# A change to a kernel

A Trainium2 kernel in raw Bass. Each change is traced through the code before it is run; then its result is given, and at the end why.

## The inputs

The reference program's inputs, by name, type and shape:

~~~text
x: float32 [3327, 256]
adj: float32 [3327, 3327]
L0_gnn_W1: float32 [256, 64]
L0_gnn_W2: float32 [64, 64]
L0_gnn_W3: float32 [256, 64]
L0_gnn_U1: float32 [2, 256, 256]
L0_gnn_U2: float32 [2, 256, 256]
L0_gnn_U3: float32 [2, 256, 256]
L0_gnn_gamma: float32 [256]
L0_gnn_beta: float32 [256]
L2_gnn_W: float32 [256]
L3_gnn_weight: float32 [256, 256]
L3_gnn_bias: float32 [256]
~~~

## The kernel

This version passes the check below. Parts that the changes do not touch are left out, as marked.

~~~python
from contextlib import ExitStack
import concourse.bass as bass
from concourse import mybir
F32, F16, I32 = mybir.dt.float32, mybir.dt.float16, mybir.dt.int32
ALU = mybir.AluOpType
ACT = mybir.ActivationFunctionType
AX = mybir.AxisListType
P = 128
N = 3327
T = (N + P - 1) // P
NP = T * P
D = 256
DK = 64
HALF = T // 2
CH = HALF * P
LC = 512
NLC = (NP + LC - 1) // LC
STEPS = 2
LN_EPS = 1e-5
P_NUC = 0.9
SCALE_A = 256.0
SCALE_P = 4096.0
SCALE_U = 64.0
T_LOW, T_HIGH = 2.5e-5, 1.1
HALVINGS = (3, 5)
AHEAD = (14.0, 30.0)
T_START = (1e-3, 2.5e-4)
SEG = (13, 26)
SORTED = (24, 72)
EXACT = 42
HALF_ULP = 1.001 * 2.0 ** -24
SLACK = 1.002
BIG = 1e5
def graph_kernel(nc, x, adj_t, adj_n, W1, W2, W3, U1, U2, U3, gamma, beta, wl2, wl3, bias, out):
    ctx = ExitStack()
    with ctx:
        def sb(name, shape, dt=F32):
            return ctx.enter_context(nc.sbuf_tensor(name, shape, dt))
        def sem(name):
            return ctx.enter_context(nc.semaphore(name))
        def dram(name, shape, dt):
            return nc.dram_tensor(name, shape, dt, kind="Internal").ap()
# ... lines 43 to 46 left out
        da_h = dram("da_h", [T, P, 2, CH], F16)
        da_l = dram("da_l", [T, P, 2, CH], F16)
        m0h = sb("m0h", [P, T, D + 2], F16)
        m0l = sb("m0l", [P, T, D], F16)
        wide = sb("wide", [P, 4 * T * D // 2])
        fbh = wide[:, 0:T * D].bitcast(F16).rearrange("p (t c) -> p t c", t=T)
        fbl = wide[:, T * D:2 * T * D].bitcast(F16).rearrange("p (t c) -> p t c", t=T)
        xr = wide[:, 0:T * D].rearrange("p (t c) -> p t c", t=T)
        yr = wide[:, T * D:2 * T * D].rearrange("p (t c) -> p t c", t=T)
        csum = xr[:, :, D // 2:D]
        m1 = wide[:, T * D:2 * T * D].bitcast(F16).rearrange("p (s t c) -> p s t c", s=2, t=T)
        q_s = sb("q_s", [P, NP], F16)
        k_h = sb("k_h", [P, NP], F16)
        k_l = sb("k_l", [P, NP], F16)
        e = sb("e", [P, NP])
        xt_h = e[:, :].bitcast(F16).rearrange("p (d n) -> p d n", d=2)
        pb = sb("pb", [P, 2, NP], F16)
        xt_l = pb
        win = pb[:, :, :].rearrange("p s n -> p (s n)").bitcast(F32)
        mask = pb[:, 0, :].rearrange("p (b c) -> p b c", b=2)
        pt = sb("pt", [P, 2, T, P], F16)
        a32 = sb("a32", [P, 2, CH])
        a_h = sb("a_h", [P, 2, CH], F16)
        a_l = sb("a_l", [P, 2, CH], F16)
        dump = sb("dump", [P, NP], F16)
        u_h = sb("u_h", [P, 12, D], F16)
        u_l = sb("u_l", [P, 12, D], F16)
        ut = sb("ut", [P, 3, 2, 4, P], F16)
        r6h = sb("r6h", [P, 6 * D], F16)
        r6l = sb("r6l", [P, 6 * D], F16)
        r2h, r2l = r6h[:, 3 * D:6 * D], r6l[:, 3 * D:6 * D]
# ... lines 78 to 120 left out
        def psum(name, cols=LC):
            return ctx.enter_context(nc.psum_tensor(name, [P, cols], F32))
# ... lines 123 to 130 left out
        consts_made = sem("consts_made")
        wq_hi, wq_split, u_hi, u_lo = sem("wq_hi"), sem("wq_split"), sem("u_hi"), sem("u_lo")
        var_ready, std_ready = sem("var_ready"), sem("std_ready")
        relu_ready, m0_hi, m0_lo = sem("relu_ready"), sem("m0_hi"), sem("m0_lo")
        h_out = sem("h_out")
        m0_in = sem("m0_in")
        xt_ready, xt_hi, xt_lo = sem("xt_ready"), sem("xt_hi"), sem("xt_lo")
        tp_ready, tp_taken = sem("tp_ready"), sem("tp_taken")
        pt_made = sem("pt_made")
        prj_ready, prj_taken = sem("prj_ready"), sem("prj_taken")
        logit_ready, logit_taken = sem("logit_ready"), sem("logit_taken")
        negmax_ready, exp_done = sem("negmax_ready"), sem("exp_done")
        flag_ready, flags_summed = sem("flag_ready"), sem("flags_summed")
        kept_ready, ph_done, pl_done = sem("kept_ready"), sem("ph_done"), sem("pl_done")
        attn_ready, attn_taken = sem("attn_ready"), sem("attn_taken")
        a_in = [sem("a_in0"), sem("a_in1")]
        a_out = [sem("a_out0"), sem("a_out1")]
        halves_in = [sem("halves_in0"), sem("halves_in1")]
        hi_done, lo_done, col_done = sem("hi_done"), sem("lo_done"), sem("col_done")
        chunk_used = sem("chunk_used")
        s_taken = sem("s_taken")
        fb_made = sem("fb_made")
        xa_out = sem("xa_out")
        h_in, y_made, y_out = sem("h_in"), sem("y_made"), sem("y_out")
        r6_in, z_ready = sem("r6_in"), sem("z_ready")
        cnt_taken, root_ready = sem("cnt_taken"), sem("root_ready")
        op_made = sem("op_made")
        g_ready, g_made = sem("g_ready"), sem("g_made")
        row_made, row_out = sem("row_made"), sem("row_out")
        def wait(eng, s, v):
            if not (isinstance(v, int) and v <= 0):
                eng.wait_ge(s, v)
        def dma_wait(sp, s, v):
            wait(sp, s, v)
            if not isinstance(v, int):
                sp.sem_inc(sp_steps, 1)
        def chunk(pass_no, i, b):
            return 2 * T * pass_no + 2 * i + b
        def split_no(pass_no, i, b):
            return chunk(pass_no - (1 if pass_no > 1 else 0), i, b)
        PG = (2 * T + 7) // 8
        UG = 3
        def group(s, i, g, operands=False):
            if s == 0:
                return PG * i + g
            return PG * T + (PG + UG) * i + (PG if operands else 0) + g
        LAST_GROUP = PG * T + (PG + UG) * T
        def rows(d, i):
            return d[bass.ts(i, P), :]
        def tiles(d):
            return d.rearrange("(t p) c -> p t c", p=P)
        wst = e[:, 0:5 * P]
        w3_s = dump[:, 0:4 * D].bitcast(F32).rearrange("p (d c) -> p d c", d=2)
        ust = pt[:, :, :, :].rearrange("p s t c -> p (s t c)").bitcast(F32)[:, 0:12 * D]
        block = ctx.enter_context(nc.Block())
        @block.sync
        def _(sp):
            def load_a(pass_no, i, b):
                g = split_no(pass_no, i, b)
                src = adj_n if pass_no == 4 else adj_t
                dma_wait(sp, hi_done, g - 1)
                dma_wait(sp, lo_done, g - 1)
                if pass_no == 0:
                    dma_wait(sp, col_done, g - 1)
                elif pass_no == 2 and isinstance(i, int) and i == 0:
                    dma_wait(sp, col_done, 2 * T)
                sp.dma_start(a32[:, b, :], src[i, :, b, :]).then_inc(a_in[b], 16)
            sp.dma_start(xr, tiles(x)).then_inc(x_in, 16)
            w5 = wst.rearrange("p (a c) -> p a c", a=5)
            for dup in range(2):
                half = slice(dup * DK, (dup + 1) * DK)
                sp.dma_start(w5[:, 0:2, half], W1.rearrange("(d p) c -> p d c", p=P)).then_inc(w_in, 16)
                sp.dma_start(w5[:, 2:4, half], W3.rearrange("(d p) c -> p d c", p=P)).then_inc(w_in, 16)
                sp.dma_start(w5[0:DK, 4, half], W2).then_inc(w_in, 16)
                sp.dma_start(w5[DK:P, 4, half], W2).then_inc(w_in, 16)
            for dst, src in ((gam, gamma), (bet, beta), (w2r, wl2), (bia, bias)):
                sp.dma_start(dst[:, :], src.partition_broadcast(P)).then_inc(w_in, 16)
            sp.dma_start(w3_s[:, :, :], wl3.rearrange("(d p) c -> p d c", p=P)).then_inc(w_in, 16)
            for s in range(STEPS):
                for n, U in enumerate((U1, U2, U3)):
                    first = (3 * s + n) * 2 * D
                    sp.dma_start(ust[:, first:first + 2 * D].rearrange("p (d c) -> p d c", d=2),
                                 U[s].rearrange("(d p) c -> p d c", p=P)).then_inc(u_in, 16)
            for b in range(2):
                load_a(0, 0, b)
            dma_wait(sp, m0_lo, 1)
            sp.dma_start(tiles(d_h), xr).then_inc(h_out, 16)
# ... lines 218 to 220 left out
            def halves_out(i):
                for b in range(2):
                    dma_wait(sp, hi_done, chunk(0, i, b) + 1)
                    dma_wait(sp, lo_done, chunk(0, i, b) + 1)
                    sp.dma_start(da_h[i, :, b, :], a_h[:, b, :]).then_inc(a_out[b], 16)
                    sp.dma_start(da_l[i, :, b, :], a_l[:, b, :]).then_inc(a_out[b], 16)
            def load_halves(i):
                for b in range(2):
                    dma_wait(sp, chunk_used, chunk(1, i, b) - 1)
                    sp.dma_start(a_h[:, b, :], da_h[i, :, b, :]).then_inc(halves_in[b], 16)
                    sp.dma_start(a_l[:, b, :], da_l[i, :, b, :]).then_inc(halves_in[b], 16)
            def attention_rows_out(i):
                dma_wait(sp, attn_taken, i + 1)
                sp.dma_start(rows(dx_h, i), r2h[:, 2 * D:3 * D]).then_inc(xa_out, 16)
                sp.dma_start(rows(dx_l, i), r2l[:, 2 * D:3 * D]).then_inc(xa_out, 16)
            def next_chunks(s, i):
                last = isinstance(i, int) and i == T - 1
                for b in range(2):
                    load_a(s + 1 if last else s, 0 if last else i + 1, b)
            def step0(i):
                if not (isinstance(i, int) and i == T - 1):
                    next_chunks(0, i)
                halves_out(i)
                if not (isinstance(i, int) and i == 0):
                    attention_rows_out(i - 1)
            step0(0)
            step0(1)
            with sp.Fori(2, T - 1) as i:
                step0(i)
            step0(T - 1)
# ... lines 251 to 258 left out
            def hidden_in(i):
                dma_wait(sp, y_made, i)
                sp.dma_start(stage[:, 0, 0:D], rows(d_h, i)).then_inc(h_in, 16)
            def operands_before(i):
                dma_wait(sp, z_ready, i)
                sp.dma_start(r6h[:, 0:2 * D], fbh[:, i, :]).then_inc(r6_in, 16)
                sp.dma_start(r6l[:, 0:2 * D], fbl[:, i, :]).then_inc(r6_in, 16)
                sp.dma_start(r6h[:, 2 * D:3 * D], m0h[:, i, 0:D]).then_inc(r6_in, 16)
                sp.dma_start(r6l[:, 2 * D:3 * D], m0l[:, i, :]).then_inc(r6_in, 16)
            def y_rows_out(i):
                dma_wait(sp, y_made, i + 1)
                sp.dma_start(rows(d_y, i), stage[:, 1, 0:D]).then_inc(y_out, 16)
            def step1(i):
                first, last = (isinstance(i, int) and i == n for n in (0, T - 1))
                if first:
                    dma_wait(sp, fb_made, 1)
                    dma_wait(sp, m0_in, 32)
                else:
                    hidden_in(i - 1)
                if last:
                    for b in range(2):
                        load_a(2, 0, b)
                else:
                    load_halves(i + 1)
                operands_before(i)
                if not first:
                    y_rows_out(i - 1)
            step1(0)
            step1(1)
            with sp.Fori(2, T - 1) as i:
                step1(i)
            step1(T - 1)
            hidden_in(T - 1)
            y_rows_out(T - 1)
            dma_wait(sp, y_out, 16 * T)
            sp.dma_start(xr, tiles(x)).then_inc(x_in, 16)
            sp.dma_start(yr, tiles(d_y)).then_inc(x_in, 16)
            def result_out(i):
                dma_wait(sp, row_made, i + 1)
                sp.dma_start(rows(out, i), xr[:, i, :]).then_inc(row_out, 16)
            for pass_no in (2, 3, 4):
                def layer(i, pass_no=pass_no):
                    if not (pass_no == 4 and isinstance(i, int) and i == T - 1):
                        next_chunks(pass_no, i)
                    if not (isinstance(i, int) and i == 0):
                        if pass_no == 4:
                            result_out(i - 1)
                layer(0)
                layer(1)
                with sp.Fori(2, T - 1) as i:
                    layer(i)
                layer(T - 1)
            result_out(T - 1)
            dma_wait(sp, row_out, 16 * T)
        @block.gpsimd
        def _(pool):
            pool.memset(ident[:, :], 0.0)
            pool.memset(unit[:, :], 0.0)
            pool.memset(m0h[:, :, D:D + 2], 1.0)
            pool.memset(flag[:, :], 0.0)
            pool.memset(all_ones[:, :], 1.0)
            pool.memset(pen[:, :], 0.0)
            pool.memset(eps[:, :], LN_EPS)
            pool.drain()
            pool.affine_select(out=unit[:, :], in_=unit[:, :], compare_op=ALU.not_equal, fill=1.0,
                               base=0, pattern=[[-1, P]], channel_multiplier=1)
            pool.affine_select(out=ident[:, :], in_=ident[:, :], compare_op=ALU.not_equal, fill=SCALE_A,
                               base=0, pattern=[[-1, P]], channel_multiplier=1).then_inc(consts_made, 1)
            pool.wait_ge(h_out, 48)
            pool.memset(csum, 0.0)
            pool.drain()
            with pool.Fori(0, T) as i:
                for b in range(2):
                    half = slice(b * HALF, (b + 1) * HALF)
                    pool.wait_ge(a_in[b], 16 * (i + 1))
                    pool.tensor_tensor(csum[:, half, :], csum[:, half, :],
                                       a32[:, b, :].rearrange("p (t c) -> p t c", t=HALF),
                                       ALU.add).then_inc(col_done, 1)
        @block.scalar
        def _(act):
            def split_hi(pass_no, i, b):
                act.wait_ge(a_in[b], 16 * (T * (pass_no - (1 if pass_no > 1 else 0)) + i + 1))
                if pass_no == 0:
                    wait(act, a_out[b], 32 * i)
                wait(act, chunk_used, chunk(pass_no, i, b) - 1)
                act.activation(a_h[:, b, :], a32[:, b, :], ACT.Copy, scale=SCALE_A).then_inc(hi_done, 1)
            def roots(n):
                act.wait_ge(var_ready, n)
                act.activation(rstd[:, :], mean[:, :, 1], ACT.Sqrt, bias=eps[:, 0:1]).then_inc(std_ready, 1)
            def operand_hi(n, src):
                act.wait_ge(relu_ready, n)
                act.activation(m0h[:, :, 0:D], src, ACT.Copy).then_inc(m0_hi, 1)
            act.wait_ge(w_in, 16 * 13)
            act.activation(wq_h[:, :, :].rearrange("p a c -> p (a c)"), wst, ACT.Copy, scale=SCALE_U)
            act.activation(w3_h[:, :, :], w3_s[:, :, :], ACT.Copy, scale=SCALE_U).then_inc(wq_hi, 1)
            act.wait_ge(consts_made, 1)
            roots(1)
            operand_hi(1, xr)
            act.wait_ge(u_in, 16 * 6)
            act.activation(u_h[:, :, :].rearrange("p a c -> p (a c)"), ust, ACT.Copy, scale=SCALE_U).then_inc(u_hi, 1)
            def take_group(n, dst, width=8 * P):
                act.wait_ge(tp_ready, n[0] + 1)
                act.activation(dst, tp[n[1] % 2][:, 0:width], ACT.Copy).then_inc(tp_taken, 1)
            def take_weights(s, i):
                wait(act, attn_ready, s * T + i)
                flat = pt[:, :, :, :].rearrange("p s t c -> p (s t c)")
                for g in range(PG):
                    w = min(8 * P, 2 * NP - g * 8 * P)
                    take_group((group(s, i, g), g), flat[:, g * 8 * P:g * 8 * P + w], w)
                act.drain().then_inc(pt_made, 1)
            def take_operands(i):
                wait(act, z_ready, i)
                for g in range(UG):
                    take_group((group(1, i, g, True), g), ut[:, g, :, :, :].rearrange("p s b c -> p (s b c)"))
            def take_xt(s):
                if s == 0:
                    act.wait_ge(wq_split, 1)
                with act.Fori(0, HALF) as j:
                    for b in range(2):
                        t = 2 * j + b
                        act.wait_ge(xt_ready, T * s + t + 1)
                        act.activation(xt_h[:, :, bass.ts(t, P)],
                                       accs[b][:, 0:2 * P].rearrange("p (d c) -> p d c", d=2),
                                       ACT.Copy).then_inc(xt_hi, 1)
            for s in range(STEPS):
                take_xt(s)
                if s == 0:
                    act.wait_ge(u_lo, 1)
                def scores(i, s=s):
                    if s == 0:
                        for b in range(2):
                            split_hi(s, i, b)
                    act.wait_ge(negmax_ready, s * T + i + 1)
                    for b in range(2):
                        cols = slice(b * CH, min((b + 1) * CH, N))
                        act.activation(e[:, cols], e[:, cols], ACT.Exp, bias=col["negmax"],
                                       accum_out=zm[:, 0, b:b + 1]).then_inc(exp_done, 1)
                    if not (isinstance(i, int) and i == 0):
                        take_weights(s, i - 1)
                        if s == 1:
                            take_operands(i - 1)
                    for b in range(2):
                        cols = slice(b * CH, (b + 1) * CH)
                        act.wait_ge(kept_ready, 2 * (s * T + i) + b + 1)
                        act.activation(pb[:, 0, cols], e[:, cols], ACT.Copy, scale=SCALE_P).then_inc(ph_done, 1)
                scores(0)
                scores(1)
                with act.Fori(2, T) as i:
                    scores(i)
                take_weights(s, T - 1)
                if s == 1:
                    take_operands(T - 1)
            for b in range(2):
                split_hi(2, 0, b)
            roots(2)
            roots(3)
            operand_hi(2, yr)
            act.wait_ge(var_ready, 4)
            act.activation(dis[:, :], rcs[:, :], ACT.Sqrt).then_inc(std_ready, 1)
            for pass_no in (2, 3, 4):
                def root(i, pass_no=pass_no):
                    if pass_no == 2:
                        act.wait_ge(cnt_taken, i + 1)
                        act.activation(col["cnt"], stage[:, 1, D:D + 1], ACT.Sqrt).then_inc(root_ready, 1)
                    if pass_no < 4:
                        act.wait_ge(var_ready, 4 + T * (pass_no - 2) + i + 1)
                        act.activation(rstd[:, 0:1], mean[:, 0, 1:2], ACT.Sqrt, bias=eps[:, 0:1]).then_inc(std_ready, 1)
                def take_hidden(i):
                    wait(act, g_ready, i)
                    take_group((LAST_GROUP + i, 0), ut[:, 0, 0, :, :].rearrange("p b c -> p (b c)"), 4 * P)
                def layer(i, pass_no=pass_no):
                    split_hi(pass_no, i, 0)
                    if pass_no == 3 and not (isinstance(i, int) and i < 2):
                        take_hidden(i - 2)
                    split_hi(pass_no, i, 1)
                    root(i - 1)
                layer(1)
                layer(2)
                with act.Fori(3, T) as i:
                    layer(i)
                if pass_no == 3:
                    take_hidden(T - 2)
                if pass_no < 4:
                    split_hi(pass_no + 1, 0, 0)
                root(T - 1)
                if pass_no == 3:
                    take_hidden(T - 1)
                if pass_no < 4:
                    split_hi(pass_no + 1, 0, 1)
        @block.vector
        def _(v):
            def ts(*a, **k):
                return v.tensor_scalar(*a, **k)
            def split_lo(pass_no, i, b):
                g = split_no(pass_no, i, b)
                v.wait_ge(hi_done, g + 1)
                v.scalar_tensor_tensor(a_l[:, b, :], a32[:, b, :], SCALE_A, a_h[:, b, :],
                                       ALU.mult, ALU.subtract).then_inc(lo_done, 1)
            def batched_stats(src, n):
                stats = cand[:, 0:6 * T].rearrange("p (t k) -> p t k", t=T)
                with v.Fori(0, T) as t:
                    v.bn_stats(stats[:, t, :], src[:, t, :])
                v.drain()
                apart, within = srt[:, 0:T], ex[:, 0:T]
                v.tensor_tensor(mean[:, :, 0], stats[:, :, 1], stats[:, :, 4], ALU.add)
                v.tensor_tensor(apart, stats[:, :, 1], stats[:, :, 4], ALU.subtract)
                v.tensor_tensor(within, stats[:, :, 2], stats[:, :, 5], ALU.add)
                v.drain()
                ts(mean[:, :, 0], mean[:, :, 0], 0.5, None, ALU.mult)
                v.scalar_tensor_tensor(apart, apart, 0.25, apart, ALU.mult, ALU.mult)
                v.drain()
                v.scalar_tensor_tensor(mean[:, :, 1], within, 1 / D, apart, ALU.mult, ALU.add)
                v.drain().then_inc(var_ready, 1)
                v.wait_ge(std_ready, n)
                v.reciprocal(rstd[:, :], rstd[:, :])
                v.drain()
            def apply(dst, src):
                with v.Fori(0, T) as t:
                    ts(dst[:, t, :], src[:, t, :], mean[:, t, 0:1], rstd[:, bass.ds(t, 1)], ALU.subtract, ALU.mult)
                v.drain()
            v.wait_ge(wq_hi, 1)
# ... lines 480 to 492 left out
            def projections(s):
                qh, ql = dump[0:DK, 0:LC], dump[0:DK, LC:2 * LC]
                if s == 1:
                    v.wait_ge(pt_made, T)
                with v.Fori(0, HALF) as j:
                    for b in range(2):
                        t = 2 * j + b
# ... lines 500 to 521 left out
            def take_logits(s, i):
                v.drain()
                for c in range(NLC):
                    w = min(LC, N - c * LC)
                    v.wait_ge(logit_ready, NLC * (s * T + i) + c + 1)
                    ts(e[:, c * LC:c * LC + w], lg[c % 3][:, 0:w], 1.0, None, ALU.mult, ALU.max,
                       accum_out=cmx[:, c:c + 1]).then_inc(logit_taken, 1)
                v.drain()
                v.reduce_max(col["negmax"], cmx[:, 0:NLC], AX.X)
                v.drain()
                ts(col["negmax"], col["negmax"], -1.0, None, ALU.mult).then_inc(negmax_ready, 1)
            def mass_above(t, dst):
                v.scalar_tensor_tensor(dump[:, 0:N], e[:, 0:N], t, e[:, 0:N], ALU.is_gt, ALU.mult, accum_out=dst)
                v.drain()
            def compare():
                ts(gg[:, 0:1], mass, col["c"], None, ALU.is_ge)
                ts(gg[:, 1:2], mass, col["c"], None, ALU.is_lt)
            def narrow():
                v.tensor_tensor(t2[:, :], gg[:, :], mf[:, :], ALU.mult)
                v.scalar_tensor_tensor(t3[:, :], gg[:, :], BIG, mf[:, :], ALU.mult, ALU.add)
                v.drain()
                v.tensor_tensor(lf[:, :], lf[:, :], t2[:, :], ALU.max)
                v.tensor_tensor(hf[:, :], hf[:, :], t3[:, :], ALU.min)
            def interpolate(ahead):
                v.drain()
                v.scalar_tensor_tensor(col["w"], lf[:, 0:1], -ahead, col["c"], ALU.mult, ALU.add)
                v.tensor_tensor(col["wf"], hf[:, 1:2], lf[:, 1:2], ALU.subtract)
                v.tensor_tensor(col["wd"], lf[:, 0:1], hf[:, 0:1], ALU.subtract)
# ... lines 550 to 559 left out
            def exact_path():
                v.memset(lf[:, 0:1], T_LOW)
                v.drain()
                with v.Fori(0, EXACT):
                    v.tensor_tensor(mid, lf[:, 0:1], hf[:, 0:1], ALU.add)
                    v.drain()
# ... lines 566 to 587 left out
            def drop_surplus():
                ts(dump[:, :], e[:, :], col["t"], 2.0, ALU.is_equal, ALU.mult)
                ts(col["inv"], col["t"], HALF_ULP, None, ALU.mult)
                ts(col["q1"], col["m"], -2.0, None, ALU.mult)
                v.drain()
                v.tensor_tensor(col["inv"], col["inv"], col["t"], ALU.add)
                v.drain()
                v.tensor_tensor_scan(win[:, 0:NP], dump[:, :], col["inv"].broadcast_to([P, NP]), col["q1"],
                                     ALU.add, ALU.min)
                v.drain()
                v.scalar_tensor_tensor(dump[:, :], win[:, 0:NP], col["t"], e[:, :], ALU.max, ALU.is_le)
                v.drain()
            def find_threshold(s, i, midway=lambda: None):
# ... lines 601 to 603 left out
                K = HALVINGS[s] + 2
# ... lines 605 to 690 left out
                if s == 0:
# ... lines 692 to 697 left out
                    for b in range(2):
# ... lines 699 to 701 left out
                        v.drain().then_inc(kept_ready, 1)
                else:
                    with v.If(worst > 8191):
                        exact_path()
                    drop_surplus()
# ... lines 707 to 711 left out
            def weights_lo(s, i):
                for b in range(2):
                    cols = slice(b * CH, (b + 1) * CH)
                    v.wait_ge(ph_done, 2 * (s * T + i) + b + 1)
                    v.scalar_tensor_tensor(pb[:, 1, cols], e[:, cols], SCALE_P, pb[:, 0, cols],
                                           ALU.mult, ALU.subtract).then_inc(pl_done, 1)
            def take_s(s, i):
                v.drain()
                v.wait_ge(chunk_used, chunk(s, i, 1) + 1)
                acc = accs[0]
                if s == 0:
                    one = bass.ds(i, 1)
                    ts(col["deg"], acc[:, D:D + 1], SCALE_A * 1e-12, None, ALU.max)
                    v.drain()
                    v.reciprocal(rrs[:, one], col["deg"])
# ... lines 727 to 729 left out
                    v.scalar_tensor_tensor(fbl[:, i, 0:D], acc[:, 0:D], rrs[:, one], fbh[:, i, 0:D],
                                           ALU.mult, ALU.subtract).then_inc(s_taken, 1)
                else:
                    one = bass.ds(i, 1)
                    wait(v, z_ready, i)
# ... lines 735 to 741 left out
            def norm_factor():
                v.drain()
                v.tensor_tensor(col["Zk"], zk[:, 0:1], zk[:, 1:2], ALU.add)
                v.drain()
                ts(col["rz"], col["Zk"], SCALE_P, None, ALU.mult)
                v.drain()
                v.reciprocal(col["rz"], col["rz"])
                v.drain()
            def take_attention(s, i):
                v.wait_ge(attn_ready, s * T + i + 1)
                if s == 0:
                    wait(v, xa_out, 32 * i)
                ts(r2h[:, 2 * D:3 * D], acc_p[:, 0:D], col["rz"], None, ALU.mult)
                v.drain()
                v.scalar_tensor_tensor(r2l[:, 2 * D:3 * D], acc_p[:, 0:D], col["rz"], r2h[:, 2 * D:3 * D],
                                       ALU.mult, ALU.subtract).then_inc(attn_taken, 1)
                v.drain()
            def take_z(i):
                v.drain()
                v.wait_ge(z_ready, i + 1)
                v.wait_ge(h_in, 16 * (i + 1))
                wait(v, y_out, 16 * i)
                v.scalar_tensor_tensor(stage[:, 1, 0:D], acc_z[:, 0:D], 1 / SCALE_U, stage[:, 0, 0:D],
                                       ALU.mult, ALU.add).then_inc(y_made, 1)
            for s in range(STEPS):
                if s == 1:
# ... lines 768 to 771 left out
                    v.drain()
                    ts(rcs[:, :], rcs[:, :], SCALE_A, None, ALU.mult)
                    v.drain()
                    v.reciprocal(rcs[:, :], rcs[:, :])
# ... lines 776 to 779 left out
                    v.drain()
                    with v.Fori(0, T) as i:
                        one = bass.ds(i, 1)
                        v.tensor_tensor(stage[:, 0, 0:D], fbh[:, i, 0:D], fbl[:, i, 0:D], ALU.add)
# ... lines 784 to 793 left out
                def head(i, s=s):
                    take_logits(s, i)
                    if s == 0:
                        for b in range(2):
                            split_lo(s, i, b)
                    v.drain()
                head(0)
# ... lines 801 to 805 left out
                def tile(i, s=s):
                    head(i)
                    if s == 1:
                        if not (isinstance(i, int) and i == 1):
                            take_z(i - 2)
                        take_s(s, i - 1)
                    find_threshold(s, i, lambda: take_attention(s, i - 1))
                    norm_factor()
                    weights_lo(s, i)
                    if s == 0:
                        take_s(s, i)
                tile(1)
                if s == 1:
                    tile(2)
                with v.Fori(3 if s == 1 else 2, T) as i:
                    tile(i)
                if s == 1:
                    take_z(T - 2)
                    take_s(s, T - 1)
                take_attention(s, T - 1)
                if s == 1:
                    take_z(T - 1)
            def chunk_lo(pass_no, i, b):
                if pass_no == 2:
                    v.wait_ge(hi_done, split_no(pass_no, i, b) + 1)
                    ts(mask[:, b, :], a32[:, b, :], 0.0, None, ALU.is_gt)
                split_lo(pass_no, i, b)
            for b in range(2):
                chunk_lo(2, 0, b)
            v.wait_ge(x_in, 48)
            batched_stats(yr, 2)
            apply(yr, yr)
            v.tensor_tensor(yr, yr, gam[:, None, :].broadcast_to([P, T, D]), ALU.mult)
            v.drain()
            v.tensor_tensor(yr, yr, bet[:, None, :].broadcast_to([P, T, D]), ALU.add)
            v.drain()
            v.tensor_tensor(xr, xr, yr, ALU.add)
            v.drain()
            batched_stats(xr, 3)
            apply(yr, xr)
            flat = wide[:, T * D:2 * T * D]
            ts(flat, flat, 0.0, None, ALU.max).then_inc(relu_ready, 1)
# ... lines 848 to 851 left out
            for pass_no in (2, 3, 4):
                def take(i, pass_no=pass_no):
                    v.drain()
                    v.wait_ge(chunk_used, chunk(pass_no, i, 1) + 1)
                    if pass_no == 2:
                        v.tensor_copy(stage[:, 1, 0:D + 1], accs[1][:, 0:D + 1])
                        v.tensor_copy(stage[:, 0, 0:D + 1], accs[0][:, 0:D + 1]).then_inc(s_taken, 1)
                        v.drain().then_inc(cnt_taken, 1)
                    elif pass_no == 3:
                        v.scalar_tensor_tensor(xr[:, i, :], accs[0][:, 0:D], 1 / SCALE_A, xr[:, i, :],
                                               ALU.mult, ALU.add).then_inc(s_taken, 1)
                    else:
                        ts(stage[:, 0, 0:D], accs[0][:, 0:D], dis[:, bass.ds(i, 1)], 1 / SCALE_A, ALU.mult,
                           ALU.mult).then_inc(s_taken, 1)
                    v.drain()
                def finish(i, pass_no=pass_no):
                    v.drain()
                    if pass_no == 4:
                        v.tensor_tensor(xr[:, i, :], xr[:, i, :], bia[:, :], ALU.add)
                        v.drain()
                        v.tensor_tensor(xr[:, i, :], xr[:, i, :], stage[:, 0, 0:D], ALU.add).then_inc(row_made, 1)
                        return
                    if pass_no == 2:
                        v.wait_ge(root_ready, i + 1)
                        ts(col["cnt"], col["cnt"], 1e-12, None, ALU.max)
                        v.drain()
                        v.reciprocal(col["inv"], col["cnt"])
                        v.drain()
                        ts(col["inv"], col["inv"], SCALE_A, None, ALU.mult)
                        v.drain()
                        v.scalar_tensor_tensor(stage[:, 0, 0:D + 1], stage[:, 1, 0:D + 1], col["inv"],
                                               stage[:, 0, 0:D + 1], ALU.mult, ALU.add)
                        v.drain()
                        v.reciprocal(col["deg"], stage[:, 0, D:D + 1])
                        v.drain()
                        v.scalar_tensor_tensor(xr[:, i, :], stage[:, 0, 0:D], col["deg"], xr[:, i, :],
                                               ALU.mult, ALU.add)
                        v.drain()
                    v.bn_stats(bst[:, 0:6], xr[:, i, :])
                    v.drain()
                    v.bn_aggr(mean[:, 0, :], bst[:, 0:6])
                    v.drain().then_inc(var_ready, 1)
                    v.wait_ge(std_ready, 4 + T * (pass_no - 2) + i + 1)
                    v.reciprocal(col["inv"], rstd[:, 0:1])
                    v.drain()
                    ts(stage[:, 1, 0:D], xr[:, i, :], mean[:, 0, 0:1], col["inv"], ALU.subtract, ALU.mult)
                    v.drain()
                    if pass_no == 2:
                        v.scalar_tensor_tensor(stage[:, 1, 0:D], stage[:, 1, 0:D], 0.0, w2r[:, :],
                                               ALU.max, ALU.mult)
                        v.drain()
                        v.tensor_copy(m1[:, 0, i, :], stage[:, 1, 0:D])
                        v.drain()
                        v.tensor_tensor(m1[:, 1, i, :], stage[:, 1, 0:D], m1[:, 0, i, :],
                                        ALU.subtract).then_inc(op_made, 1)
                    else:
                        wait(v, tp_ready, LAST_GROUP + i)
                        ts(r2h[:, 0:D], stage[:, 1, 0:D], 0.0, None, ALU.max)
                        v.drain()
                        v.scalar_tensor_tensor(r2l[:, 0:D], stage[:, 1, 0:D], 0.0, r2h[:, 0:D],
                                               ALU.max, ALU.subtract).then_inc(op_made, 1)
                def weighted(i):
                    v.drain()
                    v.wait_ge(g_ready, i + 1)
                    ts(stage[:, 1, 0:D], acc_x[:, 0:D], dis[:, bass.ds(i, 1)], 1 / SCALE_U, ALU.mult, ALU.mult)
                    v.drain()
                    v.tensor_copy(m0h[:, i, 0:D], stage[:, 1, 0:D])
                    v.drain()
                    v.tensor_tensor(m0l[:, i, :], stage[:, 1, 0:D], m0h[:, i, 0:D], ALU.subtract)
                    v.drain().then_inc(g_made, 1)
                def layer(i, pass_no=pass_no):
                    chunk_lo(pass_no, i, 0)
                    take(i - 1)
                    chunk_lo(pass_no, i, 1)
                    if pass_no == 3 and not (isinstance(i, int) and i < 2):
                        weighted(i - 2)
                    finish(i - 1)
                layer(1)
                with v.Fori(2, T) as i:
                    layer(i)
                take(T - 1)
                if pass_no == 3:
                    weighted(T - 2)
                if pass_no < 4:
                    chunk_lo(pass_no + 1, 0, 0)
                finish(T - 1)
                if pass_no == 3:
                    weighted(T - 1)
                if pass_no < 4:
                    chunk_lo(pass_no + 1, 0, 1)
        @block.tensor
        def _(pe):
            mm = pe.matmul
            def three(out, wh, wl, mh, ml, start, stop):
                mm(out, wh, mh, start=start, stop=False)
                mm(out, wh, ml, start=False, stop=False)
                return mm(out, wl, mh, start=False, stop=stop)
            def projections(s):
                if s == 0:
                    pe.wait_ge(m0_lo, 1)
                else:
                    pe.wait_ge(m0_in, 32)
                def transposed(t, b):
                    wait(pe, xt_hi, T * s + t - 1)
                    wait(pe, xt_lo, T * s + t - 1)
                    for bank, src in ((accs[b], m0h), (lg[b], m0l)):
                        for d in range(2):
                            last = mm(bank[:, d * P:(d + 1) * P], src[:, t, d * P:(d + 1) * P], unit[:, :],
                                      start=True, stop=True)
                    last.then_inc(xt_ready, 1)
                transposed(0, 0)
                transposed(1, 1)
                with pe.Fori(1, HALF) as j:
                    for b in range(2):
                        transposed(2 * j + b, b)
                pe.wait_ge(xt_hi, T * (s + 1))
                pe.wait_ge(xt_lo, T * (s + 1))
                for c in range(NLC):
# ... lines 970 to 982 left out
                    three(acc_p[:, 0:w], wq_h[0:DK, 4, :], wq_l[0:DK, 4, :], dump[0:DK, 0:w],
                          dump[0:DK, LC:LC + w], True, True).then_inc(prj_ready, 1)
            def logits(s, i):
                for c in range(NLC):
                    w = min(LC, N - c * LC)
                    n = NLC * (s * T + i) + c
                    if c < 3:
                        wait(pe, logit_taken, NLC * (s * T + i))
                    else:
                        pe.wait_ge(logit_taken, n - 2)
                    mm(lg[c % 3][:, 0:w], q_s[:, bass.ts(i, P)], k_h[:, c * LC:c * LC + w], start=True, stop=False)
                    mm(lg[c % 3][:, 0:w], q_s[:, bass.ts(i, P)], k_l[:, c * LC:c * LC + w], start=False,
                       stop=True).then_inc(logit_ready, 1)
            def start_group(n, place):
                wait(pe, tp_taken, n - (1 if place > 0 else 0))
            def attention(s, i):
                pe.wait_ge(ph_done, 2 * (s * T + i + 1))
                pe.wait_ge(pl_done, 2 * (s * T + i + 1))
                for g in range(PG):
                    start_group(group(s, i, g), g)
# ... lines 1003 to 1012 left out
            def sum_flags(s, i):
                pe.wait_ge(flag_ready, s * T + i + 1)
                mm(acc_p[:, 0:2], all_ones[:, :], flag[:, :], start=True, stop=True).then_inc(flags_summed, 1)
            def adjacency(pass_no, i):
                wait(pe, s_taken, T * pass_no + i)
                acc = accs[0]
                if pass_no == 0:
                    mm(acc[:, 0:D + 1], ident[:, :], m0h[:, i, 0:D + 1], start=True, stop=False)
                    mm(acc[:, 0:D], ident[:, :], m0l[:, i, :], start=False, stop=False)
                if pass_no == 1:
                    mm(acc[:, :], ident[:, :], fbh[:, i, :], start=True, stop=False)
                    mm(acc[:, :], ident[:, :], fbl[:, i, :], start=False, stop=False)
                for b in range(2):
                    g = chunk(pass_no, i, b)
                    if pass_no == 1:
                        pe.wait_ge(halves_in[b], 32 * (i + 1))
                    else:
                        pe.wait_ge(hi_done, split_no(pass_no, i, b) + 1)
                        pe.wait_ge(lo_done, split_no(pass_no, i, b) + 1)
                    for k in range(HALF):
                        kt = b * HALF + k
                        wh, wl = a_h[:, b, k * P:(k + 1) * P], a_l[:, b, k * P:(k + 1) * P]
                        width = (D + 1, 2 * D, D + 1, D, D)[pass_no]
                        mh, ml = {
# ... lines 1037 to 1041 left out
                        }[pass_no]
                        narrow = width if pass_no == 1 else D
                        final = kt == T - 1
                        mm(acc[:, 0:width], wh, mh, start=(pass_no > 1 and kt == 0), stop=False)
                        mm(acc[:, 0:narrow], wh, ml, start=False, stop=False)
                        last = mm(acc[:, 0:width], wl, mh, start=False, stop=final)
                        if pass_no == 2:
                            wm = mask[:, b, k * P:(k + 1) * P]
                            mm(accs[1][:, 0:width], wm, mh, start=(kt == 0), stop=False)
                            last = mm(accs[1][:, 0:D], wm, ml, start=False, stop=final)
                    last.then_inc(chunk_used, 1)
            def u_products(i):
                pe.wait_ge(r6_in, 64 * (i + 1))
                pe.wait_ge(attn_taken, T + i + 1)
                for g in range(UG):
                    start_group(group(1, i, g, True), g)
                    for n, src in enumerate((r6h, r6l)):
                        for j in range(4):
                            last = pe.transpose(tp[g % 2][:, (4 * n + j) * P:(4 * n + j + 1) * P],
                                                src[:, (4 * g + j) * P:(4 * g + j + 1) * P], unit[:, :])
                    last.then_inc(tp_ready, 1)
                pe.wait_ge(tp_taken, group(1, i, UG, True))
                wait(pe, y_made, i)
                for d in range(12):
# ... lines 1066 to 1081 left out
                def tile(i, s=s):
                    logits(s, i)
                    attention(s, i - 1)
                    adjacency(s, i)
                    sum_flags(s, i)
                    if s == 1:
                        u_products(i - 1)
# ... lines 1089 to 1127 left out
_INS = ["x", "adj_t", "adj_n", "W1", "W2", "W3", "U1", "U2", "U3", "gamma", "beta", "wl2", "wl3", "bias"]
def kernel(**inputs):
# ... lines 1130 to 1148 left out
    args = [nc.dram_tensor(n, arrays[n].shape, F32, kind="ExternalInput").ap() for n in _INS]
    out = nc.dram_tensor("out", (NP, D), F32, kind="ExternalOutput").ap()
# ... lines 1151 to 1154 left out
~~~

## The check

Each version is built for the chip and then run in the instruction-level simulator with its race detector on. The run must end, and the outputs must be finite and agree with the reference within bounds. A version can fail by a data race, a semaphore race, a deadlock, NaN or inf, wrong values, a read of memory that it has not written, or a refusal by the build. The simulator fills memory that was never written with NaN and refuses most reads of bytes that still belong to an earlier tile.

## Change 1, to the kernel above

~~~diff
--- before.py
+++ after.py
@@ -59,6 +59,7 @@
         k_h = sb("k_h", [P, NP], F16)
         k_l = sb("k_l", [P, NP], F16)
         e = sb("e", [P, NP])
+        e2 = e[:, :].rearrange("p (b c) -> p b c", b=2)
         xt_h = e[:, :].bitcast(F16).rearrange("p (d n) -> p d n", d=2)
         pb = sb("pb", [P, 2, NP], F16)
         xt_l = pb
@@ -175,6 +176,10 @@
                 return PG * i + g
             return PG * T + (PG + UG) * i + (PG if operands else 0) + g
         LAST_GROUP = PG * T + (PG + UG) * T
+        def loaded(pass_no, i, b, odd=None):
+            if pass_no > 1 and (i % 2 if odd is None else odd):
+                return e2[:, b, :]
+            return a32[:, b, :]
         def rows(d, i):
             return d[bass.ts(i, P), :]
         def tiles(d):
@@ -185,16 +190,17 @@
         block = ctx.enter_context(nc.Block())
         @block.sync
         def _(sp):
-            def load_a(pass_no, i, b):
+            def load_a(pass_no, i, b, odd=None):
                 g = split_no(pass_no, i, b)
                 src = adj_n if pass_no == 4 else adj_t
-                dma_wait(sp, hi_done, g - 1)
-                dma_wait(sp, lo_done, g - 1)
+                ahead = 2 if pass_no < 2 or (pass_no == 2 and isinstance(i, int) and i == 0) else 4
+                dma_wait(sp, hi_done, g + 1 - ahead)
+                dma_wait(sp, lo_done, g + 1 - ahead)
                 if pass_no == 0:
                     dma_wait(sp, col_done, g - 1)
                 elif pass_no == 2 and isinstance(i, int) and i == 0:
                     dma_wait(sp, col_done, 2 * T)
-                sp.dma_start(a32[:, b, :], src[i, :, b, :]).then_inc(a_in[b], 16)
+                sp.dma_start(loaded(pass_no, i, b, odd), src[i, :, b, :]).then_inc(a_in[b], 16)
             sp.dma_start(xr, tiles(x)).then_inc(x_in, 16)
             w5 = wst.rearrange("p (a c) -> p a c", a=5)
             for dup in range(2):
@@ -290,6 +296,10 @@
             step1(T - 1)
             hidden_in(T - 1)
             y_rows_out(T - 1)
+            dma_wait(sp, ph_done, 4 * T)
+            dma_wait(sp, pl_done, 4 * T)
+            for b in range(2):
+                load_a(2, 1, b)
             dma_wait(sp, y_out, 16 * T)
             sp.dma_start(xr, tiles(x)).then_inc(x_in, 16)
             sp.dma_start(yr, tiles(d_y)).then_inc(x_in, 16)
@@ -297,16 +307,20 @@
                 dma_wait(sp, row_made, i + 1)
                 sp.dma_start(rows(out, i), xr[:, i, :]).then_inc(row_out, 16)
             for pass_no in (2, 3, 4):
-                def layer(i, pass_no=pass_no):
-                    if not (pass_no == 4 and isinstance(i, int) and i == T - 1):
-                        next_chunks(pass_no, i)
+                def layer(i, odd=None, pass_no=pass_no):
+                    beyond = isinstance(i, int) and i > T - 3
+                    if not (pass_no == 4 and beyond):
+                        for b in range(2):
+                            load_a(pass_no + 1 if beyond else pass_no, i + 2 - T if beyond else i + 2, b, odd)
                     if not (isinstance(i, int) and i == 0):
                         if pass_no == 4:
                             result_out(i - 1)
                 layer(0)
                 layer(1)
-                with sp.Fori(2, T - 1) as i:
-                    layer(i)
+                with sp.Fori(1, HALF - 1) as j:
+                    layer(2 * j, False)
+                    layer(2 * j + 1, True)
+                layer(T - 2)
                 layer(T - 1)
             result_out(T - 1)
             dma_wait(sp, row_out, 16 * T)
@@ -336,12 +350,12 @@
                                        ALU.add).then_inc(col_done, 1)
         @block.scalar
         def _(act):
-            def split_hi(pass_no, i, b):
+            def split_hi(pass_no, i, b, odd=None):
                 act.wait_ge(a_in[b], 16 * (T * (pass_no - (1 if pass_no > 1 else 0)) + i + 1))
                 if pass_no == 0:
                     wait(act, a_out[b], 32 * i)
                 wait(act, chunk_used, chunk(pass_no, i, b) - 1)
-                act.activation(a_h[:, b, :], a32[:, b, :], ACT.Copy, scale=SCALE_A).then_inc(hi_done, 1)
+                act.activation(a_h[:, b, :], loaded(pass_no, i, b, odd), ACT.Copy, scale=SCALE_A).then_inc(hi_done, 1)
             def roots(n):
                 act.wait_ge(var_ready, n)
                 act.activation(rstd[:, :], mean[:, :, 1], ACT.Sqrt, bias=eps[:, 0:1]).then_inc(std_ready, 1)
@@ -426,16 +440,18 @@
                 def take_hidden(i):
                     wait(act, g_ready, i)
                     take_group((LAST_GROUP + i, 0), ut[:, 0, 0, :, :].rearrange("p b c -> p (b c)"), 4 * P)
-                def layer(i, pass_no=pass_no):
-                    split_hi(pass_no, i, 0)
+                def layer(i, odd=None, pass_no=pass_no):
+                    split_hi(pass_no, i, 0, odd)
                     if pass_no == 3 and not (isinstance(i, int) and i < 2):
                         take_hidden(i - 2)
-                    split_hi(pass_no, i, 1)
+                    split_hi(pass_no, i, 1, odd)
                     root(i - 1)
                 layer(1)
                 layer(2)
-                with act.Fori(3, T) as i:
-                    layer(i)
+                layer(3)
+                with act.Fori(2, HALF) as j:
+                    layer(2 * j, False)
+                    layer(2 * j + 1, True)
                 if pass_no == 3:
                     take_hidden(T - 2)
                 if pass_no < 4:
@@ -449,10 +465,10 @@
         def _(v):
             def ts(*a, **k):
                 return v.tensor_scalar(*a, **k)
-            def split_lo(pass_no, i, b):
+            def split_lo(pass_no, i, b, odd=None):
                 g = split_no(pass_no, i, b)
                 v.wait_ge(hi_done, g + 1)
-                v.scalar_tensor_tensor(a_l[:, b, :], a32[:, b, :], SCALE_A, a_h[:, b, :],
+                v.scalar_tensor_tensor(a_l[:, b, :], loaded(pass_no, i, b, odd), SCALE_A, a_h[:, b, :],
                                        ALU.mult, ALU.subtract).then_inc(lo_done, 1)
             def batched_stats(src, n):
                 stats = cand[:, 0:6 * T].rearrange("p (t k) -> p t k", t=T)
@@ -825,11 +841,11 @@
                 take_attention(s, T - 1)
                 if s == 1:
                     take_z(T - 1)
-            def chunk_lo(pass_no, i, b):
+            def chunk_lo(pass_no, i, b, odd=None):
                 if pass_no == 2:
                     v.wait_ge(hi_done, split_no(pass_no, i, b) + 1)
-                    ts(mask[:, b, :], a32[:, b, :], 0.0, None, ALU.is_gt)
-                split_lo(pass_no, i, b)
+                    ts(mask[:, b, :], loaded(pass_no, i, b, odd), 0.0, None, ALU.is_gt)
+                split_lo(pass_no, i, b, odd)
             for b in range(2):
                 chunk_lo(2, 0, b)
             v.wait_ge(x_in, 48)
@@ -919,16 +935,17 @@
                     v.drain()
                     v.tensor_tensor(m0l[:, i, :], stage[:, 1, 0:D], m0h[:, i, 0:D], ALU.subtract)
                     v.drain().then_inc(g_made, 1)
-                def layer(i, pass_no=pass_no):
-                    chunk_lo(pass_no, i, 0)
+                def layer(i, odd=None, pass_no=pass_no):
+                    chunk_lo(pass_no, i, 0, odd)
                     take(i - 1)
-                    chunk_lo(pass_no, i, 1)
+                    chunk_lo(pass_no, i, 1, odd)
                     if pass_no == 3 and not (isinstance(i, int) and i < 2):
                         weighted(i - 2)
                     finish(i - 1)
                 layer(1)
-                with v.Fori(2, T) as i:
-                    layer(i)
+                with v.Fori(1, HALF) as j:
+                    layer(2 * j, False)
+                    layer(2 * j + 1, True)
                 take(T - 1)
                 if pass_no == 3:
                     weighted(T - 2)
~~~

### Trace

1. Hunks in order.
- `e2` is a new view of `e` ([P, 3328] F32) as [P, 2, 1664].
- `loaded` selects `e2[:, b, :]` for odd rows of passes 2 to 4, else `a32[:, b, :]`.
- `load_a` gets `odd` and `ahead`; its waits on `hi_done` and `lo_done` become `g + 1 - ahead`; its destination is `loaded(...)`; the semaphore stays `a_in[b]`.
- After `y_rows_out(T - 1)` come waits on `ph_done` and `pl_done` for 4T, then `load_a(2, 1, b)`.
- The sync `layer` loads row i+2; the loop is paired over j, with T-2 and T-1 peeled.
- `split_hi`, `split_lo`, `chunk_lo` and the mask read `loaded(...)`.
- The scalar and vector loops are paired over j.

2. Sizes: T = 26, HALF = 13, CH = 1664, NP = 3328. `e2` covers exactly 2 × 1664 = 3328 columns. No memory is added. A DMA writes SBUF, and ScalarE and VectorE read F32 SBUF, so the operands are legal.

3. Does every row get loaded once, in order? Rows 0 and 1 of pass 2 come from `load_a(2, 0, b)` and `load_a(2, 1, b)`. The sync `layer(0)` and `layer(1)` load rows 2 and 3. `Fori(1, HALF - 1)` has j = 1..11, so i = 2..23, loading rows 4..25. `layer(24)` has `beyond` true and loads row 24 + 2 - 26 = 0 of the next pass; `layer(25)` loads row 1. Pass 4 skips both. The sequence is complete.

4. Do the loops of the readers agree? Scalar: 1, 2, 3, then j = 2..12 giving 4..25; row 0 is peeled at the previous tail. Vector: 1, then j = 1..12 giving 2..25. Python rows use `i % 2`, register rows get an explicit `odd`. Sync at i = 2j loads row 2j+2, even, with `False`; at 2j+1, odd, with `True`. Writer and readers pick the same buffer. `take_hidden(0)` and `take_hidden(1)` fall in scalar rows 2 and 3, as they must.

5. Is `e` free when row 1 of pass 2 lands? The last accesses printed for `e` are the Exp, `drop_surplus`, the `pb` copy before `ph_done`, and `weights_lo` before `pl_done`. 2 × (T + 25) + 2 = 104 = 4T, so `dma_wait(sp, ph_done, 4 * T)` and `dma_wait(sp, pl_done, 4 * T)` cover the last tile. Vector work on `e` that precedes `kept_ready` precedes the Exp-side copy through that semaphore. Lines of `find_threshold` are left out, but nothing after `weights_lo` in the printed code touches `e`. This overwrite is ordered.

6. Is each buffer free on reuse? Row i of a pass has g = 2(T(pass-1) + i) + b. The load waits for `hi_done` and `lo_done` of at least g - 3, which is completion of chunk g - 4: row i-2, same b, same buffer. For row 2 of pass 2, b = 0: g = 56, wait 53, so chunk 52 = (2, 0, 0) is split by both engines. The mask read stands before the `split_lo` of the same chunk on VectorE's strict queue. Crossing passes: row 0 of pass 3 has g = 104, wait 101, chunk 100 = row 24 of pass 2, in `a32`. That holds too.

7. Can it deadlock? The load of (2, 1, 0) has g = 54 and waits for 51; pass 0 alone gives 52. For b = 1 it waits for 52. The load of row 2 waits for 53, which scalar makes in `split_hi(2, 0, 0)` after step 1, needing only `a_in[0]`. The `xr` and `yr` loads are issued before it. No cycle appears.

8. What does the arrival wait now mean? The reader uses `act.wait_ge(a_in[b], 16 * (T * (pass_no - 1) + i + 1))` for pass 2 on, and the only increment is `.then_inc(a_in[b], 16)`. Before the change, loading chunk g required `hi_done` ≥ g - 1, the split of chunk g - 2. That split had itself waited for the previous load on this `a_in[b]`. So at most one DMA was in flight per semaphore.

9. After the change, first candidate: `load_a(2, 0, 0)` is issued in `step1(T - 1)`, bringing `a_in[0]` from 416 toward 432. `load_a(2, 1, 0)` follows after waits on `y_made` 26, `ph_done` 104, `pl_done` 104, `hi_done` 51 and `lo_done` 51. Does any of these imply that the first load has landed? `hi_done` 51 is pass 0 work. `y_made`, `ph_done` and `pl_done` come from step 1, which reads `a_h` from `halves_in`, never `a32`. None waits on `a_in[0]` itself. Both DMAs add to `a_in[0]`, total 448, and scalar waits for 432.

10. Could queue order save it? Both are issued from sync. The Trainium skill's DMA page states that completion is not FIFO per issuing engine, that up to 16 engines each post +1 independently, and that two in-flight DMAs sharing one semaphore can let the earlier threshold pass before the earlier DMA has fully landed. Its remedy is one semaphore per in-flight slot. Here the slots number four (`a32` and `e2`, two halves each) and the semaphores two.

11. Middle trip: row 10 of pass 3, b = 0. g = 2(52 + 10) = 124, issued at `hi_done` ≥ 121, when chunk 120 (row 8) is split. The load of row 9 on `a_in[0]` may be outstanding: only row 8's arrival is implied. Scalar waits for 16 × (52 + 9 + 1) = 992 for row 9, and increments of row 10 can contribute. The pattern recurs through pass 4. Last trip: rows 24 and 25 of pass 4 overlap likewise; only the wait for row 25 needs every increment.

12. Do the other DMA semaphores show overlap with a partial wait? `y_out`, `h_in` and `xa_out` issue again only after the consumer's wait on the previous total; `halves_in` waits for both of its 16s; `row_out` is waited on only in total. The overlap on `a_in[b]` is new with this change.

13. Weighing: coverage, parity, buffer reuse, the overwrite of `e` and progress all close. What stays open is the wait on `a_in[b]`, which increments of two unordered DMAs can meet, likely first at 432 for row 0 of pass 2. The consequent stale read of `a32` or `e2` is the same fault seen from memory; the wait is met before that read. The values could still come out right where the earlier load happens to land first, but a race detector looks at ordering. The forecast is a semaphore race; the remaining chance is a detector that takes DMAs of one queue as ordered.

Verdict before the run: it fails with a semaphore race (chance of passing: 10 in 100).

### Result

The version failed with a semaphore race.

~~~text
SemaphoreRace: Activation (I-1024) waits for semaphore $135 a_in0 >= 464, which can be met by SP (I-348) (incremented it to 464) and also by SP (I-354) (incremented it to 480): on hardware the wait may pass after either.
~~~

## Trying a fix

Steps 8 to 11 found it. For pass 2, row 2, `split_hi` waits for `a_in0` at 16 × (26 + 2 + 1) = 464; I-354 is the load of row 3, reaching 480. Each of the four slots needs its own semaphore and its own count of loads.

~~~diff
--- before.py
+++ after.py
@@ -146,4 +146,5 @@
         attn_ready, attn_taken = sem("attn_ready"), sem("attn_taken")
         a_in = [sem("a_in0"), sem("a_in1")]
+        e_in = [sem("e_in0"), sem("e_in1")]
         a_out = [sem("a_out0"), sem("a_out1")]
         halves_in = [sem("halves_in0"), sem("halves_in1")]
@@ -181,4 +182,8 @@
                 return e2[:, b, :]
             return a32[:, b, :]
+        def arrival(pass_no, i, b, odd=None):
+            if pass_no > 1 and (i % 2 if odd is None else odd):
+                return e_in[b]
+            return a_in[b]
         def rows(d, i):
             return d[bass.ts(i, P), :]
@@ -201,5 +206,6 @@
                 elif pass_no == 2 and isinstance(i, int) and i == 0:
                     dma_wait(sp, col_done, 2 * T)
-                sp.dma_start(loaded(pass_no, i, b, odd), src[i, :, b, :]).then_inc(a_in[b], 16)
+                sp.dma_start(loaded(pass_no, i, b, odd),
+                             src[i, :, b, :]).then_inc(arrival(pass_no, i, b, odd), 16)
             sp.dma_start(xr, tiles(x)).then_inc(x_in, 16)
             w5 = wst.rearrange("p (a c) -> p a c", a=5)
@@ -352,5 +358,11 @@
         def _(act):
             def split_hi(pass_no, i, b, odd=None):
-                act.wait_ge(a_in[b], 16 * (T * (pass_no - (1 if pass_no > 1 else 0)) + i + 1))
+                landed = arrival(pass_no, i, b, odd)
+                if pass_no == 0:
+                    act.wait_ge(landed, 16 * (i + 1))
+                elif landed is a_in[b]:
+                    act.wait_ge(landed, 8 * (T * pass_no + i + 2))
+                else:
+                    act.wait_ge(landed, 8 * (T * (pass_no - 2) + i + 1))
                 if pass_no == 0:
                     wait(act, a_out[b], 32 * i)
~~~

A slot's next load waits for the split of its last one, so no later increment can meet a wait on that slot's semaphore. Even row 0 of pass 2 waits for 432 after 27 loads; odd row 1 waits for 16 after one; each further row of a slot adds 16. The new risks are a wrong count, two more semaphores, and a race on `e` in left-out lines that the first error hid. The counts close for all three passes, so a pass is likely. Chance of passing: 87 in 100.

The patched version passed the check.

The pass confirms that, for the checker, separate semaphores for the four slots close the fault, and that the counts in `split_hi` end all three passes; it also found no race on `e`, in the left-out lines either. The patched version was not run on a chip. It is a cure: both buffers and the loads two rows ahead stay, and the price is two semaphores, with no wait added.

## Why change 1 failed

The Trainium skill's DMA page decides it: completion is not FIFO per issuing engine, so when two DMAs in flight share a semaphore, a wait for the earlier one's count can pass before the earlier one's data has landed. Before the change, the wait of `load_a` for `hi_done` of `g - 1` protected these lines, since that split had waited for the previous load on the same `a_in[b]`. A chip could therefore split stale data; not run.

The trace in hindsight. The forecast was right. Steps 8 to 10 decided it: shorter waits, two loads on `a_in[b]`, no queue order to help.

Steps 9 and 13 placed the fault "first at 432 for row 0 of pass 2". The checker named row 2 instead, and the message does not say why no earlier row was named; the run leaves open whether row 0 was exposed.

Step 7 is false in "needing only `a_in[0]`": `split_hi(2, 0, 0)` also waits for `chunk_used` of 104 - 1 = 103, and the load waits for `lo_done` of 53. The patched version keeps both waits, so its pass settles the deadlock doubt for the checker.

Step 5 rested partly on left-out lines of `find_threshold`; the pass bears it out for the checker. Steps 3, 4 and 6, on coverage, parity and reuse, fit the patched version.

To carry over. When a change adds a second buffer so that loads are issued further ahead, check whether two loads can now be outstanding on one completion semaphore while a reader waits for the earlier count. A wait that protects the buffer's reuse does not show that the other buffer's load has landed.
